# A change to a kernel

A Trainium2 kernel in Tile. Each change is traced through the code before it is run; then its result is given, and at the end why.

## The inputs

From the reference program:

~~~python
kernel_name = 'mk_seq_postln_d1_jaxref_r4_fa05a4'
~~~

The reference program's inputs, by name, type and shape:

~~~text
L0_attn_x: float32 [8, 1024, 256]
L0_attn_Wq: float32 [256, 256]
L0_attn_bq: float32 [256]
L0_attn_Wk: float32 [256, 256]
L0_attn_bk: float32 [256]
L0_attn_Wv: float32 [256, 256]
L0_attn_bv: float32 [256]
L0_attn_Wo: float32 [256, 256]
L0_attn_bo: float32 [256]
L0_ffn_router_w0: float32 [256, 32]
L0_ffn_wg0: float32 [32, 256, 128]
L0_ffn_wu0: float32 [32, 256, 128]
L0_ffn_wd0: float32 [32, 128, 256]
L0_ffn_router_w1: float32 [256, 32]
L0_ffn_wg1: float32 [32, 256, 128]
L0_ffn_wu1: float32 [32, 256, 128]
L0_ffn_wd1: float32 [32, 128, 256]
~~~

## The kernel

This version passes the check below. Parts that the changes do not touch are left out, as marked.

~~~python
from collections import defaultdict
from contextlib import ExitStack, nullcontext
import numpy as np
import concourse.bass as bass
import concourse.tile as tile
from concourse import mybir
from concourse.bass import ds, ts
from concourse.masks import make_identity
from concourse._compat import with_exitstack
F32 = mybir.dt.float32
F32R = mybir.dt.float32r
BF16 = mybir.dt.bfloat16
I32 = mybir.dt.int32
U32 = mybir.dt.uint32
AF = mybir.ActivationFunctionType
ALU = mybir.AluOpType
AX = mybir.AxisListType
P = 128
B, L, D = 8, 1024, 256
H, DH = 16, 16
E, HID, TOPK = 32, 128, 2
NG = H // 4
NTB = L // P
NT = B * NTB
NV = B * 2 * NG
CAP = B * L
BLK = 128
NBLK = B * L * TOPK // BLK + E
LEVELS = (2, 4, 6, 7, 8)
DONE = {b: (b * L * TOPK + E * (BLK - 1)) // BLK for b in LEVELS}
EARLY = ((B - 1) * L * TOPK - E * (BLK - 1)) // BLK
RUN = NBLK - E // 2
NOWHERE = 1 << 22
EPS = 1e-5
SPB = 2 * NG * NTB
NS = B * SPB
LEAD = 5
FIRST = 3
DMA = 4
MAX, TABLES, TAIL, MAKE, SCATTER, PARTS = range(6)
RATES = {"pe": (0.28, 0.7), "dve": (0.14, 0.8), "act": (0.2, 0.8), "pool": (1.25, 1.5)}
LAST_RATES = {**RATES, "dve": (0.28, 0.8)}
END_RATES = {"pe": (0.4, 0.7), "dve": (1.0, 1.0), "act": (0.3, 0.8), "pool": (1.25, 1.5)}
BLOCK_RATES = {"pe": (0.35, 0.7), "dve": (0.42, 0.8), "act": (0.4, 0.8), "pool": (0.31, 1.1)}
PINNED = True
KQ = 96
QPARTS = (0, 1, 2, 0, 1, 0)
KPARTS = (0, 0, 0, 1, 1, 2)
def bc(ap, axis, n):
    ap = ap.unsqueeze(axis)
    shape = list(ap.shape)
    shape[axis] = n
    return ap.to_broadcast(shape)
@with_exitstack
def postln_attn_moe_kernel(ctx: ExitStack, tc: tile.TileContext, x, xt, w, small, bo, wgu0, wd0, wgu1, wd1,
                           rope, out):
    nc = tc.nc
    PSUM = bass.MemoryType.PSUM
    const = ctx.enter_context(tc.tile_pool(name="const", bufs=1))
    dram = ctx.enter_context(tc.tile_pool(name="dram", bufs=1, space=bass.MemoryType.DRAM))
    xs = [dram.tile([E * CAP, D], F32, name=f"xs{g}") for g in range(2)]
    md = [dram.tile([E * CAP, 2], F32, name=f"md{g}") for g in range(2)]
    yk = [dram.tile([2 * B * L + NBLK * BLK, D], F32, name=f"yk{g}") for g in range(2)]
    yd = dram.tile([B * L, D], F32, name="yd")
    qd = [dram.tile([H, 2, 6, DH // 2, L], BF16, name=f"qd{i}") for i in range(2)]
    kd = [dram.tile([H, 2, 6, DH // 2, L], BF16, name=f"kd{i}") for i in range(2)]
    avd = [dram.tile([H, 32, L], F32, name=f"avd{i}") for i in range(2)]
    rzd = [dram.tile([P, 64], F32, name=f"rzd{i}") for i in range(2)]
    xv = x.rearrange("b l d -> (b l) d").rearrange("(t p) d -> p t d", p=P)
    ydv = yd.rearrange("(t p) d -> p t d", p=P)
    order = tc.keep_in_program_order
    def load(dst, src):
        return order(nc.sync.dma_start(dst, src))
    class InOrder:
        pinned = False
        def __init__(self, engine):
            self.engine, self.last = engine, {}
        def __getattr__(self, name):
            f = getattr(self.engine, name)
            def traced(*a, **k):
                i = f(*a, **k)
                self.last.pop("other", None)
                self.last["other"] = i.ins
                return order(i) if InOrder.pinned else i
            return traced
    pe, act, dve, gps = (InOrder(e) for e in (nc.tensor, nc.scalar, nc.vector, nc.gpsimd))
    def scatter_rows(kind, out, rows, src):
        last = [i for k, i in gps.last.items() if k != kind]
        with tc.issue_after(last[-1]) if last else nullcontext():
            ins = nc.gpsimd.indirect_dma_start(out=out[:, :], out_offset=bass.IndirectOffsetOnAxis(ap=rows, axis=0),
                                               in_=src, in_offset=None).ins
        gps.last.pop(kind, None)
        gps.last[kind] = ins
        return ins
    ident = const.tile([P, P], F32, name="ident")
    make_identity(nc, ident)
    epsc = const.tile([P, 1], F32, name="epsc")
    nc.vector.memset(epsc, EPS)
    iota_e = const.tile([P, E], F32, name="iota_e")
    nc.gpsimd.iota(iota_e, pattern=[[1, E]], base=0, channel_multiplier=0,
                   allow_small_or_imprecise_dtypes=True)
    iota_p = const.tile([P, 1], F32, name="iota_p")
    nc.gpsimd.iota(iota_p, pattern=[[1, 1]], base=0, channel_multiplier=1,
                   allow_small_or_imprecise_dtypes=True)
    count = const.tile([P, 2 * E], F32, name="count")
    nc.vector.memset(count, 0.0)
    make, attn, after, rest, final = (ExitStack() for _ in range(5))
    def pool(stack, name, bufs, side="left", **kw):
        return stack.enter_context(tc.tile_pool(name=name, bufs=bufs, side=side, **kw))
    t2, t4 = pool(rest, "t2", 3, "right"), pool(rest, "t4", 4, "right")
    t1, w4 = pool(after, "t1", 1, "right"), pool(after, "w4", 4, "right")
    a1, a2, a3 = (pool(attn, f"a{i}", i, "right") for i in (1, 2, 3))
    qs, ks, vt, free = [None] * 3, [None] * 3, [None] * 2, {}
    def ring(stack, i):
        r = pool(stack, f"ring{i}", 1, "right")
        qs[i] = r.tile([KQ + 3, 4, 512], BF16, name=f"qs{i}")
        ks[i] = r.tile([KQ + 3, 2, 4, 512], BF16, name=f"ks{i}")
    def values_of(stack, i):
        vt[i] = pool(stack, f"vt{i}", 1, "right").tile([P, NTB, H, DH + 1], F32, name=f"vt{i}")
    ring(attn, (NV - 1) % 3)
    values_of(attn, (B - 1) % 2)
    for step, what, i in ((NS - NTB, ring, (NV - 2) % 3), (NS - 2 * NTB, ring, (NV - 3) % 3),
                          (SPB * (B - 1), values_of, B % 2)):
        free[step] = ExitStack()
        what(free[step], i)
    wpool = pool(make, "wpool", 1)
    cs = wpool.tile([P, 2, L], F32, name="cs")
    wqT, wkT = ([wpool.tile([P, 2, 2, P], F32R, name=f"w{n}T{i}") for i in range(2)] for n in "qk")
    wvT = [wpool.tile([P, 2, D], F32R, name=f"wvT{i}") for i in range(2)]
    bqc = wpool.tile([P, 2], F32, name="bqc")
    bkc = wpool.tile([P, 2], F32, name="bkc")
    zero = wpool.tile([P, D], F32, name="zero")
    nowhere = wpool.tile([P, E, 2], F32, name="nowhere")
    identb = a1.tile([P, P], BF16, name="identb")
    nc.vector.tensor_copy(identb, ident)
    woT = [t1.tile([P, 2, D], F32R, name=f"woT{i}") for i in range(2)]
    wr = t1.tile([P, 2, 2 * E], F32, name="wr")
    bob = t1.tile([P, D], F32, name="bob")
    iota_k = t1.tile([P, 2], F32, name="iota_k")
    nc.gpsimd.iota(iota_k, pattern=[[1, 2]], base=0, channel_multiplier=0,
                   allow_small_or_imprecise_dtypes=True)
    onesb = t1.tile([P, P], BF16, name="onesb")
    nc.vector.memset(onesb, 1.0)
    before = t1.tile([P, P], BF16, name="before")
    nc.gpsimd.memset(before, 1.0)
    nc.gpsimd.affine_select(out=before, in_=before, compare_op=ALU.is_gt, fill=0.0, base=0,
                            pattern=[[1, P]], channel_multiplier=-1)
    iota_t = t1.tile([P, NT], F32, name="iota_t")
    nc.gpsimd.iota(iota_t, pattern=[[2 * P, NT]], base=0, channel_multiplier=2,
                   allow_small_or_imprecise_dtypes=True)
    p1 = pool(after, "p1", 3, space=PSUM)
    p2 = pool(attn, "p2", 2, space=PSUM)
    pa = pool(attn, "pa", 1, space=PSUM)
    w4k = pool(make, "w4k", 2)
    xp = pool(make, "xp", 2)
    rp = pool(make, "rp", 3)
    def ps2(name):
        return p2.tile([P, 2, 512], F32, tag="p2", name=name)
    def bank(name, dt=F32):
        return p1.tile([P, 512], dt, tag="p1", name=name)
    xin = {}
    def load_x(b, half):
        xin[b, half] = w4k.tile([P, 2, 512], F32, tag="xin", name=f"xin{b}_{half}")
        load(xin[b, half], xt[b, half])
    def split(hi, lo, src):
        nc.scalar.copy(hi, src)
        nc.vector.tensor_tensor(lo, src, hi, ALU.subtract)
    av = pa.tile([P, 512], F32, name="av")
    nc.vector.memset(av, 0.0)
    with tc.tile_pool(name="wload", bufs=1) as wl:
        wn = wl.tile([P, 4, 2, D], F32, name="wn")
        nc.scalar.dma_start(wn[:, 0:2], w[:, 0:2])
        for half in range(2):
            load_x(0, half)
        sm = wl.tile([P, 6], F32, name="sm")
        nc.scalar.dma_start(sm, small[:, 0:6])
        load(cs, rope)
        nc.scalar.dma_start(wn[:, 2:4], w[:, 2:4])
        bo1 = wl.tile([P, D], F32, name="bo1")
        load(bo1, bo.partition_broadcast(P))
        load(wr.rearrange("p c e -> p (c e)"), small[:, 6:])
        nc.vector.tensor_copy(bkc, sm[:, 0:2])
        nc.vector.tensor_copy(bqc, sm[:, 2:4])
        bvc = sm[:, 4:6]
        wof = wn[:, 3]
        for n, dst in enumerate((wkT, wqT, wvT, woT)):
            split(*(t if n >= 2 else t.rearrange("p c a m -> p c (a m)") for t in dst), wn[:, n])
        bvr = wl.tile([P, 2, P], F32, name="bvr")
        nc.vector.memset(bvr, 1.0)
        for c in range(2):
            nc.vector.tensor_scalar_mul(bvr[:, c, :], bvr[:, c, :], bvc[:, c : c + 1])
        ps = ps2("psbo")
        for c in range(2):
            nc.tensor.matmul(ps[:, 0, 0:D], bvr[:, c, :], wof[:, c, :], start=(c == 0), stop=(c == 1))
        nc.vector.tensor_tensor(bob, bo1, ps[:, 0, 0:D], ALU.add)
    for i in range(3):
        nc.gpsimd.memset(ks[i][KQ : KQ + 3], 1.0)
    for v in vt:
        nc.gpsimd.memset(v[:, :, :, DH:], 1.0)
    nc.gpsimd.memset(zero, 0.0)
    nc.gpsimd.memset(nowhere[:, :, 0], float(NOWHERE))
    nc.gpsimd.memset(nowhere[:, :, 1], 0.0)
    ptp = pool(make, "ptp", 6)
    def zeros(g, q):
        def first(a):
            return a.rearrange("(e n) d -> n e d", e=E)[0:P]
        load(first(xs[g])[:, ts(q, 8), :], bc(zero, 1, 8))
        if q == 0:
            load(first(md[g]), nowhere)
    xT, raw, pt = {}, {}, {}
    def products(out, lhs, rhs, part):
        steps = [(i, j, c) for i, j in ((0, 0), (0, 1), (1, 0)) for c in range(2)]
        for n, (i, j, c) in enumerate(steps):
            if n % part == 0:
                yield int(n > 0), dict(pe=0.64)
            pe.matmul(out, lhs(i, c), rhs(j, c), start=n == 0, stop=n == len(steps) - 1)
    def split_x(b, half, eng):
        x = xin.pop((b, half))
        hi, lo = xT[b, half] = [xp.tile([P, 2, 512], F32R, tag=f"xT{i}", name=f"xT{b}_{half}_{i}") for i in range(2)]
        for c in range(2):
            yield 1, dict(act=0.5)
            act.copy(hi[:, c, :], x[:, c, :])
        for c in range(2):
            yield 1, dict(pool=1.2)
            eng.tensor_tensor(lo[:, c, :], x[:, c, :], hi[:, c, :], ALU.subtract)
    def project_qk(b, op, half):
        r = raw[b, op, half] = rp.tile([P, 2, 512], F32, tag="raw", name=f"raw{b}_{op}_{half}")
        x = xT[b, half]
        w, bias = ((wqT, bqc), (wkT, bkc))[op]
        for a in range(2):
            yield 1, dict(bank=1)
            ps = bank(f"psqk{b}_{op}_{half}_{a}")
            yield from products(ps, lambda i, c: w[i][:, c, a, :], lambda j, c: x[j][:, c, :], 3)
            yield 0, dict(act=0.57, bank=-1)
            act.activation(r[:, a, :], ps, AF.Identity, bias=bias[:, a : a + 1])
    def project_v(b, half):
        x = xT[b, half]
        for t in (0, 2):
            yield 1, dict(bank=1)
            ps = bank(f"psv{b}_{half}_{t}").rearrange("p (t d) -> p t d", t=2)
            for k in range(2):
                yield k, {}
                yield from products(ps[:, k, :], lambda i, c: x[i][:, c, ts(t + k, P)], lambda j, c: wvT[j][:, c, :], 6)
            yield 0, dict(act=0.48, bank=-1)
            act.copy(vt[b % 2][:, ds(half * 4 + t, 2), :, 0:DH], ps.rearrange("p t (h i) -> p t h i", h=H))
    def rotate(b, op, half, eng):
        r = raw.pop((b, op, half))
        t = w4k.tile([P, 2, 512], F32, tag="rt", name=f"rt{b}_{op}_{half}")
        h, m, l = pt[b, op, half] = [ptp.tile([P, 2, 512], BF16, tag="pt", name=f"pt{b}_{op}_{half}_{i}")
                                     for i in range(3)]
        cos, sin = (cs[:, i, ts(half, 512)] for i in range(2))
        for dst, by in ((t, sin), (r, cos)):
            for a in range(2):
                yield 0, dict(pool=1.22)
                eng.tensor_tensor(dst[:, a, :], r[:, a, :], by, ALU.mult)
        for a, sign in ((0, ALU.subtract), (1, ALU.add)):
            for dst in (h, r):
                yield 0, dict(pool=1.22)
                eng.tensor_tensor(dst[:, a, :], r[:, a, :], t[:, 1 - a, :], sign)
        for dst, a, b in ((m, r, h), (r, r, h), (l, r, m)):
            yield 0, dict(pool=2.1)
            eng.tensor_tensor(dst, a, b, ALU.subtract)
    def store_parts(b, op, half, heads=range(H)):
        src = pt[b, op, half]
        dst, parts = ((qd, QPARTS), (kd, KPARTS))[op]
        rows = ds(heads.start * 8, len(heads) * 8)
        for i in sorted(range(6), key=lambda i: parts[i]):
            load(dst[b % 2][heads.start : heads.stop, half, i], src[parts[i]][rows].rearrange("p a t -> p (a t)"))
    def unit(v):
        b, i = divmod(v, 2 * NG)
        return b, *divmod(i, NG)
    def load_stack(v, op):
        b, half, g = unit(v)
        src, dst = ((qd, qs[v % 3]), (kd, ks[v % 3]))[op]
        for i in range(2) if op else (half,):
            load(dst[0:KQ, i] if op else dst[0:KQ],
                 src[b % 2][ts(g, 4), i].rearrange("h b i (a t) -> (b i a) h t", a=2))
    negm = {}
    def max_tile(m):
        v, k = divmod(m, 2 * NTB)
        t, j = divmod(k, 4)
        if k == 0:
            negm[v] = a2.tile([P, 4, NTB // 2], F32, tag="negm", name=f"negm{v}")
        ps = ps2(f"psm{v}_{k}")
        for c in range(2):
            pe.matmul(ps[:, c, :], qs[v % 3][0:KQ, j, ts(t, P)],
                      ks[v % 3][0:KQ, c, j, :], start=True, stop=True)
        dve.tensor_reduce(negm[v][:, j, t : t + 1], ps.rearrange("p a n -> p (a n)"), AX.X,
                          ALU.max, negate=True)
    def finish_max(v):
        yield 0, {}
        n = negm.pop(v)
        p = a2.tile([P, 3, 4, NTB // 2], BF16, tag="negp", name=f"negp{v}")
        yield 0, dict(dve=0.1)
        dve.tensor_copy(p[:, 0], n)
        yield 1, dict(dve=0.2)
        dve.tensor_tensor(p[:, 1], n, p[:, 0], ALU.subtract)
        dve.tensor_tensor(n, n, p[:, 0], ALU.subtract)
        yield 1, dict(dve=0.1)
        dve.tensor_tensor(p[:, 2], n, p[:, 1], ALU.subtract)
        yield 2, dict(pe=0.06, bank=1)
        ps = bank(f"psn{v}", BF16)[0:48, 0:P]
        pe.transpose(ps, p.rearrange("p s j t -> p (s j t)"), identb)
        yield 0, dict(act=0.16, bank=-1)
        nm = a2.tile([48, P], BF16, tag="nm", name=f"nm{v}")
        act.copy(nm, ps)
        load(qs[v % 3][KQ : KQ + 3].rearrange("s j (t p) -> s (j t) p", p=P), nm)
    es = {}
    def score(v, c, j, wide):
        if j == 0:
            es[v, c] = a3.tile([P, 4, 512], F32, tag="es", name=f"es{v}_{c}")
        if wide and j % 2:
            return
        n = 2 if wide else 1
        name = f"pss{v}_{c}_{j}"
        ps = ps2(name) if wide else bank(name).rearrange("p (n q) -> p n q", n=1)
        for i in range(n):
            pe.matmul(ps[:, i, :], ks[v % 3][:, c // 4, j + i, ts(c % 4, P)], qs[v % 3][:, j + i, :], start=True, stop=True)
        act.activation(es[v, c][:, j : j + n, :], ps, AF.Exp, scale=DH ** -0.5)
    def values(v, c):
        b, half, g = unit(v)
        e = es.pop((v, c))
        for j in range(4):
            pe.matmul(av[ds(32 * j, DH + 1), :], vt[b % 2][:, c, 4 * g + j, :], e[:, j, :],
                      start=(c == 0), stop=(c == NTB - 1))
    def keep_values(v, c):
        b, half, g = unit(v)
        if c == NTB - 1:
            ev = a2.tile([P, 512], F32, tag="ev", name=f"ev{v}")
            act.copy(ev, av)
            left["act"] = min(left["act"] - 0.48, 0)
            load(avd[b % 2][ts(g, 4), :, ts(half, 512)], ev)
    def inverse_std(eng, v, r, t, nb, mv):
        mean, var = mv[:, :, 0], mv[:, :, 1]
# ... lines 335 to 350 left out
    NH = NTB // 2
    S = 2 * NH
    def tail(b, half):
        nm = f"{b}_{half}"
        tiles = ds(b * NTB + half * NH, NH)
        def small(pool, shape, tag, dt=F32):
            return pool.tile(shape, dt, tag=tag, name=f"{tag}{nm}")
        side, on = (gps, "pool") if b < B - 1 else (dve, "dve")
        def cost(us):
            return {on: us * (2 if on == "pool" else 1)}
        copy, cp = (act.copy, "act") if b < B - 1 else (dve.tensor_copy, "dve")
        yield 0, {}
        src = avd[b % 2][:, :, ts(half, 512)]
        z = small(t1, [P, 64], "z")
        load(z, src[:, DH, :].rearrange("h (t n) -> h t n", n=64))
        w = small(w4, [P, 2, 512], "w4")
        for c in range(2):
            load(w[:, c, :], src[ts(c, 8), 0:DH, :])
        last = (b, half) == (B - 1, 1)
        keep = pool(final, "t2b", 1) if last else t2
        rows = small(keep, [P, NH, D], "rows")
        load(rows, xv[:, tiles, :])
        yield DMA, dict(dve=0.5)
        rz = rzd[half]
        dve.reciprocal(z, z)
        load(rz, z)
        rzb = small(w4, [P, 2, 512], "w4")
        for c in range(2):
            load(rzb[:, c, :], bc(rz.rearrange("(h t) n -> h (t n)", h=H)[ts(c, 8)], 1, DH))
        yield 1, dict(dve=1.2) if last else dict(pool=2.4)
        (dve if last else gps).tensor_tensor(rows, rows, bc(bob, 1, NH), ALU.add)
        ab = [small(w4, [P, 2, 512], "w4", F32R) for i in range(2)]
        for c in range(2):
            yield (2 * DMA, 1)[c], cost(0.6)
# ... lines 385 to 388 left out
        for c in range(2):
            yield 1, cost(0.6)
            side.tensor_tensor(ab[1][:, c, :], w[:, c, :], ab[0][:, c, :], ALU.subtract)
        st = small(t1, [P, NH, 6], "bst")
        mv = small(t1, [P, NH, 2], "mv")
        for t in (0, 2):
            yield 1, dict(bank=1)
            ps = bank(f"pso{nm}_{t}").rearrange("p (t d) -> p t d", t=2)
            for k in range(2):
                yield k, {}
                yield from products(ps[:, k, :], lambda i, c: ab[i][:, c, ts(t + k, P)], lambda j, c: woT[j][:, c, :], 6)
            yield 0, dict(dve=0.6, bank=-1)
            r = rows[:, t : t + 2, :]
# ... lines 402 to 405 left out
        for t in (0, 2):
            yield 0, dict(dve=0.2)
            for i in (t, t + 1):
                dve.bn_aggr(mv[:, i, :], st[:, i, :])
        v, r, t, nb = (small(t1, [P, NH], f"is{i}") for i in range(4))
        yield from inverse_std(dve, v, r, t, nb, mv)
        for t in range(NH):
            yield 1, dict(act=0.4)
            act.activation(rows[:, t, :], rows[:, t, :], AF.Identity, bias=nb[:, t : t + 1], scale=r[:, t : t + 1])
        load(ydv[:, tiles, :], rows)
        yT = small(w4, [P, 2, 512], "w4")
        for ic in range(2):
            yield 1, dict(pe=0.43, bank=1)
# ... lines 419 to 422 left out
            copy(yT[:, ic, :], ps)
        lg = small(t1, [P, NH, 2 * E], "lg")
        yield 1, dict(pe=0.86, bank=1)
        pl = bank(f"psl{nm}")[:, 0 : NH * 2 * E]
        for t in range(NH):
            for ic in range(2):
                pe.matmul(pl[:, ts(t, 2 * E)], yT[:, ic, ts(t, P)], wr[:, ic, :], start=(ic == 0), stop=(ic == 1))
        yield 0, {cp: 0.3, "bank": -1}
        copy(lg.rearrange("p t e -> p (t e)"), pl)
        lg = lg.rearrange("p t (g e) -> p (t g) e", g=2)
        m = small(t1, [P, S], "rm")
        yield 1, dict(dve=0.34)
        dve.tensor_reduce(m, lg, AX.X, ALU.max)
# ... lines 436 to 444 left out
        dve.tensor_tensor(lg, lg, bc(m, 2, E), ALU.mult)
        m8 = small(t1, [P, S, 8], "m8")
        i8 = small(t1, [P, S, 8], "i8", U32)
        for s0 in (0, NH):
            yield 0, dict(dve=0.41)
            for s in range(s0, s0 + NH):
                dve.max(m8[:, s, :], lg[:, s, :])
        for s0 in (0, NH):
            yield 0, dict(dve=0.41)
            for s in range(s0, s0 + NH):
                dve.max_index(i8[:, s, :], m8[:, s, :], lg[:, s, :])
        ix = small(t1, [P, NH, 2, 2], "ix")
        mt = small(keep if last else t4, [P, NH, 2, 2, 2], "mt")
        yield 1, dict(dve=0.1, pool=0.8)
        dve.tensor_copy(ix, i8[:, :, 0:2].rearrange("p (t g) k -> p t g k", g=2))
        for g in range(2):
            gps.tensor_tensor(mt[:, :, g, :, 0], bc(iota_t[:, tiles], 2, 2), bc(iota_k, 1, NH), ALU.add)
            gps.tensor_scalar_mul(mt[:, :, g, :, 1],
                                        m8[:, :, 0:2].rearrange("p (t g) k -> p t g k", g=2)[:, :, g, :], 0.5)
        oh = small(t1, [P, NH, 2, 2, E], "oh")
        yield 0, dict(dve=0.6)
        dve.tensor_tensor(oh.rearrange("p t g k e -> p (t g k) e"), bc(ix.rearrange("p t g k -> p (t g k)"), 2, E),
                          bc(iota_e, 1, 4 * NH), ALU.is_equal)
        oh = oh.rearrange("p t g k e -> p (t g) k e")
        c = small(t1, [P, NH, 2 * E], "rc", BF16)
        cum = small(t1, [P, NH + 1, 2 * E], "rcum", BF16)
        yield 1, dict(dve=0.4)
        dve.tensor_tensor(c.rearrange("p t (g e) -> p (t g) e", g=2), oh[:, :, 0, :], oh[:, :, 1, :], ALU.add)
# ... lines 473 to 482 left out
        pe.matmul(total, onesb, cum[:, NH, :], start=True, stop=True)
        r = small(t1, [P, NH, 2 * E], "rr")
        yield 0, dict(dve=0.5, bank=-1)
        dve.tensor_tensor(r, flat.rearrange("p (t e) -> p t e", t=NH), bc(count, 1, NH), ALU.add)
        dve.tensor_tensor(count, count, total, ALU.add)
        yield 1, cost(0.6)
        side.tensor_tensor(oh, oh, bc(r.rearrange("p t (g e) -> p (t g) e", g=2), 2, 2), ALU.mult)
        rk = small(t1, [P, NH * 4], "rk")
        spos = small(keep if last else t4, [P, NH * 4], "spos", I32)
        yield 1, dict(dve=0.6)
        dve.tensor_reduce(rk, oh.rearrange("p s k e -> p (s k) e"), AX.X, ALU.add)
# ... lines 494 to 500 left out
    def scatter(b, rows, mt, spos, groups):
        yield 1, {}
        for g in groups:
            for dst, name in ((xs, "rows"), (md, "meta")):
                for t in range(NH):
                    for k in range(2):
                        yield (t == 0 and k == 0), dict(pool=1.04)
                        i = (t * 2 + g) * 2 + k
                        sca = scatter_rows("rows", dst[g], spos[:, i : i + 1],
                                           rows[:, t, :] if dst is xs else mt[:, t, g, k, :])
                        tc.declare_no_dep(sca, group=f"{name}{g}", reason="each row has a slot of its own")
                        tc.add_to_no_dep_group(f"{name}{g}", sca)
# ... lines 513 to 516 left out
    upto, same = (t1.tile([E2, E2], F32, name=n) for n in ("upto", "same"))
    grp = t1.tile([E2, 2, P], F32, name="grp")
    iota_b, ind, pos = (t1.tile([E2, NBLK], F32, name=n) for n in ("iota_b", "ind", "pos"))
    base_e, round_up = (t1.tile([E2, 1], F32, name=n) for n in ("base_e", "round_up"))
    nc.gpsimd.memset(upto, 1.0)
    nc.gpsimd.affine_select(out=upto, in_=upto, compare_op=ALU.is_ge, fill=0.0, base=0,
                            pattern=[[1, E2]], channel_multiplier=-1)
    nc.gpsimd.memset(upto[0:E, E:E2], 0.0)
    nc.gpsimd.memset(grp, 0.0)
    nc.gpsimd.memset(same, 0.0)
    for g in range(2):
        nc.gpsimd.memset(grp[ts(g, E), g, :], 1.0)
        nc.gpsimd.memset(same[ts(g, E), ts(g, E)], 1.0)
    nc.gpsimd.iota(iota_b, pattern=[[1, NBLK]], base=0, channel_multiplier=0,
                   allow_small_or_imprecise_dtypes=True)
    nc.gpsimd.iota(base_e, pattern=[[1, 1]], base=0, channel_multiplier=CAP,
                   allow_small_or_imprecise_dtypes=True)
    nc.vector.tensor_scalar_add(base_e[E:E2], base_e[E:E2], float(-E * CAP))
    nc.vector.memset(round_up[0:E], 0.0)
    nc.vector.memset(round_up[E:E2], float(BLK - 1))
    table, used = {}, []
    def numbers(nm, what, src, n, row, dst):
        yield 1, dict(pe=0.5, bank=1)
        ps = bank(f"pst{nm}{what}")[:, 0 : 2 * NBLK].rearrange("p (g n) -> p g n", g=2)
        for g in range(len(dst)):
            pe.matmul(ps[:, g, 0:n], grp[:, g, :], src[:, 0:n], start=True, stop=True)
        yield 0, dict(dve=0.5, bank=-1)
        for g, (d, i) in enumerate(dst):
            dve.tensor_scalar(d, ps[row, g, i:n], *{"e": (1.0 / CAP, 0.0), "r": (1.0, 0.0), "o": (1.0, float(BLK))}[what],
                              op0=ALU.mult, op1=ALU.add)
    def tables(level):
        last = level == len(LEVELS) - 1
        cols = t1.tile([E2, 8], F32, tag="cols", name=f"cols{level}")
        cnt, nb, ends, first, off, lim = (cols[:, i : i + 1] for i in range(6))
        nbi = t1.tile([E2, 1], I32, tag="nbi", name=f"nbi{level}")
        upto_now = t1.tile([E2, 1], F32, tag=f"used{level % 2}", name=f"used{level}")
        t, i, p = (t1.tile([E2, NBLK], F32, tag=f"r{i}", name=f"r{level}_{i}") for i in range(3))
# ... lines 554 to 599 left out
            dve.tensor_tensor(pos, pos, t, ALU.subtract)
            yield 0, dict(dve=0.6)
            dve.scalar_tensor_tensor(pos, ind, float(-BLK), pos, op0=ALU.mult, op1=ALU.add)
            yield 0, dict(dve=0.6)
            dve.tensor_scalar(i, ind, base_e, None, op0=ALU.mult)
            dve.tensor_tensor(t, i, t, ALU.add)
            def places(tab, row):
                return [(tab[row, EARLY:NBLK], EARLY), (tab[row, NBLK : 2 * NBLK], 0)]
            for what, src, tab, row in (("e", i, table["br"], slice(0, 1)), ("r", t, table["br"], slice(32, 33)),
                                        ("o", pos, table["o"], slice(0, P))):
                yield from numbers(level, what, src, NBLK, row, places(tab, row))
            yield 0, dict(dve=0.2)
            dve.tensor_copy(table["run"], table["o"][0:1, RUN : 2 * NBLK : NBLK])
    todo = defaultdict(list)
    def at(step, task):
        todo[step].append(task)
    flows, now = [], [-1 << 20]
    left = defaultdict(float, bank=1)
    def flow(priority, slot, gen):
        f = [priority, slot, {}, gen]
        flows.append(f)
        flows.sort(key=lambda f: f[0])
        advance(f, max(slot, now[0]))
    def advance(f, slot):
        try:
            gap, f[2] = next(f[3])
            f[1] = slot + gap
        except StopIteration:
            flows[:] = [i for i in flows if i is not f]
    def run(slot, rates):
        now[0] = slot
        for e, (rate, most) in rates.items():
            left[e] = min(left[e] + rate, most)
        while True:
            for f in list(flows):
                need = f[2]
                if need.get("bank", 0) > 0 and f[0] > MAX and flows[0][0] == MAX:
                    continue
                if f[1] <= slot and all(left[e] > 0 for e, t in need.items() if t > 0 and (f[0] > MAX or e == "bank")):
                    for e, t in need.items():
                        left[e] -= t
                    for e in ("dve", "act"):
                        left[e] += need.get("pe", 0)
                    advance(f, slot)
                    break
            else:
                return
    def make_parts(b, op, half):
        yield from rotate(b, op, half, gps)
        yield DMA // 2, {}
        store_parts(b, op, half)
        if (b, op, half) == (B - 1, 0, 1):
            make.close()
    def make_qkv(b):
        for half in range(2):
            yield from split_x(b, half, gps)
            yield 2, {}
        for op, half in ((1, 0), (1, 1), (0, 0), (0, 1)):
            yield from project_qk(b, op, half)
            flow(PARTS, 0, make_parts(b, op, half))
            if op == 0:
                yield from project_v(b, half)
    for b in range(1, B):
        s0 = SPB * (b - 1) if b > 1 else -NTB - LEAD
        for half in range(2):
            at(s0 - 10 + half, lambda b=b, h=half: load_x(b, h))
        at(s0 - 6 * (b > 1), lambda b=b: flow(MAKE, -1 << 20, make_qkv(b)))
    for step, stack in free.items():
        at(step, stack.close)
    for v in range(2, NV):
        for op in (1, 0):
            at(NTB * (v - 2) + (FIRST if v % (2 * NG) == 0 else 0), lambda v=v, o=op: load_stack(v, o))
    for v in range(NV):
        at(NTB * v - LEAD - 1, lambda v=v: flow(MAX, 2 * (NTB * v - LEAD), finish_max(v)))
    for b in range(B):
        for half in range(2):
            step = SPB * b + NG * NTB * (half + 1) + 1
            at(step, lambda b=b, h=half, s=step: flow(TAIL, 2 * s, tail(b, h)))
    def through(gen):
        for _ in gen:
            pass
    for half in range(2):
        through(split_x(0, half, nc.vector))
    for op, half in ((1, 0), (1, 1), (0, 0), (0, 1)):
        through(project_qk(0, op, half))
        through(rotate(0, op, half, nc.gpsimd if (op, half) == (0, 1) else nc.vector))
    for half in range(2):
        through(project_v(0, half))
    for op, half, n in ((1, 0, 4), (1, 1, 4), (1, 0, H), (0, 0, 4)):
        store_parts(0, op, half, range(4) if n == 4 else range(4, H))
    for op in (1, 0):
        load_stack(0, op)
    for op, half in ((1, 1), (0, 0)):
        store_parts(0, op, half, range(4, H))
    for op in (1, 0):
        load_stack(1, op)
    store_parts(0, 0, 1)
    for i in range(8):
        g, q = divmod(i, 4)
        at(8 * i, lambda g=g, q=q: zeros(g, q))
    weights = ((wgu0, wd0), (wgu1, wd1))
    wts = [[None, None], [None, None]]
    def open_weights(stack, g, i, side):
        shape, n = (([P, E, 2, 2, HID], 2), ([P, E, D], 4))[i]
        t = wts[g][i] = pool(stack, f"we{g}_{i}", 1, side).tile(shape, F32, name=f"we{g}_{i}")
        if i == 0:
            t = t.rearrange("p e i j f -> p e (i j f)")
        return [lambda q=q: load(t[:, ts(q, n)], weights[g][i][:, ts(q, n)]) for q in range(E // n)]
    mp, ex = {}, [ExitStack() for _ in range(2)]
    st, expert, row0 = {}, {}, {}
    xload = []
    AHEAD = 4
    def registers(engine, row, g, n, top, into, after):
        with tc.issue_after(after) if after is not None else nullcontext():
            _, v = nc.values_load_multi_w_load_instructions(
                table["br"][row : row + 1, ds(g * NBLK + n, AHEAD)], engines=[engine], min_val=0, max_val=top,
                skip_runtime_bounds_check_because="the table holds no others")
        for i in range(AHEAD):
            into[g, n + i] = v[i]
    def fetch(g, n):
        if (g, n) in st:
            return
        if n % AHEAD == 0:
            registers(mybir.EngineType.SP, 32, g, n, E * CAP - BLK, row0, xload[-1] if xload and n != RUN else None)
        r0 = row0.pop((g, n))
        xb = mp[4].tile([P, D], F32, tag="xb", name=f"xb{g}_{n}")
        mb = mp[9].tile([P, 2], F32, tag="mb", name=f"mb{g}_{n}")
        for dst, src in ((xb, xs), (mb, md)):
            ld = load(dst, src[g][ds(r0, BLK), :])
            if g == 0 and n < EARLY:
                tc.declare_no_dep(ld.ins, group="late", reason="these blocks were full before")
                tc.add_to_no_dep_group("early", ld.ins)
        xload.append(ld.ins)
        st[g, n] = [xb, mb]
    def turn(g, n):
        xb, mb = st[g, n]
        ps = banks("px", f"px{g}_{n}")[:, 0 : 2 * BLK].rearrange("p (j n) -> p j n", j=2)
        for j in range(2):
            order(nc.tensor.transpose(ps[:, j, :], xb[:, j:D:2], ident))
        xbT = mp[2].tile([P, 2, BLK], F32, tag="xbT", name=f"xbT{g}_{n}")
        order(nc.vector.tensor_copy(xbT, ps))
        i = g * NBLK + n
        to = mp[9].tile([P, 1], I32, tag="to", name=f"to{g}_{n}")
        if g == 0 and n < EARLY:
            order(nc.vector.tensor_copy(to, mb[:, 0:1]))
        else:
            a = mp[2].tile([P, 1], F32, tag="a", name=f"a{g}_{n}")
            order(nc.vector.scalar_tensor_tensor(a, iota_p, table["o"][:, i : i + 1], table["far"],
                                                 op0=ALU.is_lt, op1=ALU.mult))
            order(nc.vector.tensor_tensor(a, a, mb[:, 0:1], ALU.add))
            order(nc.vector.scalar_tensor_tensor(to, iota_p, float(2 * B * L + n * BLK), a, op0=ALU.add, op1=ALU.min))
        st[g, n] = [xbT, mb, to]
    def up(g, n):
# ... lines 753 to 764 left out
        h = mp[2].tile([P, HID], F32, tag="h", name=f"h{g}_{n}")
        order(nc.scalar.activation(h, pgu[:, 0:HID], AF.Silu))
        order(nc.vector.tensor_tensor(h, h, pgu[:, HID : 2 * HID], ALU.mult))
        st[g, n].append(h)
    def turn_h(g, n):
        h = st[g, n][3]
        ps = banks("ph", f"ph{g}_{n}")[:, 0:BLK]
        order(nc.tensor.transpose(ps, h, ident))
        hT = mp[2].tile([P, BLK], F32, tag="hT", name=f"hT{g}_{n}")
        order(nc.scalar.copy(hT, ps))
        st[g, n].append(hT)
    def down(g, n):
        _, mb, to, _, hT = st.pop((g, n))
# ... lines 778 to 781 left out
        yb = mp[3].tile([P, D], F32, tag="yb", name=f"yb{g}_{n}")
# ... lines 783 to 790 left out
    BEFORE = 16
    def behind_run(g):
        return nc.values_load(table["run"][:, g : g + 1], min_val=0, max_val=BLK,
                              skip_runtime_bounds_check_because="a number of a block's rows")
    def group(g, between):
        def blocks(start, stop, between=lambda n: None):
            for n in range(start, stop + 7):
                for lag, stage in ((0, fetch), (5, up), (3, turn), (6, turn_h), (7, down)):
                    if start <= n - lag < stop:
                        stage(g, n - lag)
                between(n)
        more = []
        def also(n):
            if n == RUN - BEFORE:
                more.append(behind_run(g))
            between(n)
        blocks(0, RUN, also)
        for n in range(0):
            fetch(1, n)
        with tc.If(more[0] < BLK):
            gps.last.clear()
            blocks(RUN, NBLK)
        gps.last.clear()
        xload.clear()
    def open_tables():
        kp = pool(ctx, "kp", 1)
        table["far"] = kp.tile([P, 1], F32, name="far")
        nc.gpsimd.memset(table["far"], float(NOWHERE))
        table["br"] = kp.tile([33, 2 * NBLK], I32, name="br")
        table["run"] = kp.tile([1, 2], I32, name="run")
        table["o"] = kp.tile([P, 2 * NBLK], BF16, name="tab")
    def open_experts():
        for n in (2, 3, 4, 9):
            mp[n] = pool(ctx, f"m{n}", n)
        for i, part in enumerate(open_weights(ex[0], 0, 0, "left")):
            at(NS - 2 * SPB // NG + 2 + i, part)
    def open_down():
        for i, part in enumerate(open_weights(ex[0], 0, 1, "left")):
            at(NS - NTB + 2 + i // 2, part)
    at(SPB * (B - 1) + 1, open_tables)
# ... lines 831 to 833 left out
    def tasks(step):
        for task in todo.pop(step, []):
            task()
# ... lines 837 to 839 left out
    for step in range(-NTB - LEAD, NS + 1):
# ... lines 841 to 843 left out
        live = 0 <= step < NS
# ... lines 845 to 847 left out
        if live:
            assert c or v not in negm
            score(v, c, 0, not more)
        if more:
# ... lines 852 to 866 left out
    InOrder.pinned = False
    attn.close()
    one, own = ExitStack(), {}
    ring5 = pool(one, "ring", 5, space=PSUM)
    def banks(tag, name):
        if own:
            return own[tag].tile([P, 512], F32, tag=tag, name=name)
        return ring5.tile([P, 512], F32, tag="ring", name=name)
    parts = []
    def between(n):
        tasks(NS + 1 + n)
# ... lines 878 to 882 left out
        if n == EARLY:
            one.close()
            after.close()
            rest.close()
            for tag in ("px", "pg", "ph", "py"):
                own[tag] = pool(ctx, tag, 2, space=PSUM)
            parts.extend(open_weights(ex[1], 1, 0, "right"))
        if n > EARLY and not flows and wts[1][1] is None:
            final.close()
            parts.extend(open_weights(ex[1], 1, 1, "right"))
        if parts and n % 2:
            parts.pop(0)()
    group(0, between)
    ex[0].close()
    fp = ctx.enter_context(tc.tile_pool(name="fp", bufs=1))
    f3 = ctx.enter_context(tc.tile_pool(name="f3", bufs=6))
    f4 = ctx.enter_context(tc.tile_pool(name="f4", bufs=4))
    acc = fp.tile([P, NT, D], F32, name="acc")
    ov = out.rearrange("b l d -> (b l) d").rearrange("(t p) d -> p t d", p=P)
    CT = 2
    NF = NT // CT
    EVERY = 2.7
    LATE = NF // 2
    part = {}
    def rows_in(g, i, pool):
        if g == 0:
            load(acc[:, ts(i, CT), :], ydv[:, ts(i, CT), :])
        r = part[g, i] = pool.tile([P, CT, 2, D], F32, tag="r", name=f"r{g}_{i}")
        ld = load(r.rearrange("p t k d -> p t (k d)"),
                  yk[g][0 : 2 * B * L].rearrange("(t p k) d -> p t (k d)", p=P, k=2)[:, ts(i, CT), :])
        b = next(b for b in LEVELS if i * CT < b * NTB)
        if g and b < B:
            tc.declare_no_dep(ld.ins, group=f"behind{b}", reason="these tokens' rows are all of the blocks before")
            tc.add_to_no_dep_group(f"read{b}", ld.ins)
    def group_rows(i):
        return acc[:, ts(i, CT), :]
    def finish(i0, n):
        t0 = i0 * CT
        n *= CT
        mv = f4.tile([P, n, 2], F32, tag="mv", name=f"mvf{i0}")
        st = f4.tile([P, n, 6], F32, tag="bst", name=f"bstf{i0}")
# ... lines 924 to 929 left out
        v, r, t, nb = (f4.tile([P, n], F32, tag=f"is{k}", name=f"isf{i0}_{k}") for k in range(4))
# ... lines 931 to 936 left out
    def store(i):
        yield 0, {}
        load(ov[:, ts(i, CT), :], group_rows(i))
    S1 = now[0] + 16
    def pair(g, i, eng):
        r = part[g, i]
        paired.append((g, i))
        yield 0, dict(dve=0.6) if eng is dve else dict(pool=1.2)
        eng.tensor_tensor(r[:, :, 0, :], r[:, :, 0, :], r[:, :, 1, :], ALU.add)
    def add(g, i):
        yield 0, dict(dve=0.6)
        rows = group_rows(i)
        dve.tensor_tensor(rows, rows, part.pop((g, i))[:, :, 0, :], ALU.add)
        if g and i < LATE and i % 4 == 3:
            flow(TAIL, 0, finish(i - 3, 4))
    seq = [(1 + EVERY * i, 0, i) for i in range(NF)]
    for i in range(NF):
        b = next(b for b in LEVELS if i * CT < b * NTB)
        seq.append((max(DONE[b] + 8, EVERY * (i + 2) + 1), 1, i))
    seq = [(max(n, int(1 + EVERY * k)), g, i) for k, (n, g, i) in enumerate(sorted(seq))]
    behind = [(g, i) for n, g, i in seq if n > RUN + 5]
    paired = []
    def combine():
        for k, (n, g, i) in enumerate(seq):
            if (g, i) in behind:
                return
            yield max(0, S1 + n - now[0]), {}
            rows_in(g, i, f3)
            if k >= 2:
                yield from pair(*seq[k - 2][1:], gps)
            if k >= 3:
                yield from add(*seq[k - 3][1:])
    GROUP_RATES = {"dve": (0.75, 1.0), "act": (0.8, 1.0), "pool": (0.6, 1.3)}
    flow(MAKE, S1, combine())
    InOrder.pinned = True
    def between(n):
        run(S1 + n, GROUP_RATES)
    group(1, between)
    ex[1].close()
    fr = ctx.enter_context(tc.tile_pool(name="fr", bufs=NF - LATE))
    for g, i in behind:
        rows_in(g, i, fr)
    late = {}
    def moments(i):
        rows = group_rows(i)
        mv = late[i] = fr.tile([P, CT, 2], F32, tag="mv", name=f"mvl{i}")
        st = fr.tile([P, CT, 6], F32, tag="bst", name=f"bstl{i}")
        for j in range(CT):
            dve.bn_stats(st[:, j, :], rows[:, j, :])
        for j in range(CT):
            dve.bn_aggr(mv[:, j, :], st[:, j, :])
        act.activation(mv[:, :, 1], mv[:, :, 1], AF.Sqrt, bias=epsc)
    def norm(i):
        rows, mv = group_rows(i), late.pop(i)
        nb = fr.tile([P, CT], F32, tag="nb", name=f"nbl{i}")
        dve.reciprocal(mv[:, :, 1], mv[:, :, 1])
        dve.scalar_tensor_tensor(nb, mv[:, :, 0], -1.0, mv[:, :, 1], op0=ALU.mult, op1=ALU.mult)
        for j in range(CT):
            act.activation(rows[:, j, :], rows[:, j, :], AF.Identity, bias=nb[:, j : j + 1], scale=mv[:, j, 1:2])
    while flows:
        run(now[0] + 1, {e: (1.0, 1.0) for e in GROUP_RATES})
    for i in range(LATE, NF + 4):
        if i < NF and (1, i) not in paired:
            through(pair(1, i, gps))
        if LATE <= i - 1 < NF:
            if (1, i - 1) in part:
                through(add(1, i - 1))
            moments(i - 1)
        if LATE <= i - 2 < NF:
            norm(i - 2)
        if LATE <= i - 4:
            through(store(i - 4))
def rope_table():
    inv = np.float32(1.0) / np.float32(10000.0) ** (np.arange(0, DH, 2, dtype=np.float32) / np.float32(DH))
    freqs = np.outer(inv, np.arange(L, dtype=np.float32))
    rows = np.stack([np.cos(freqs), np.sin(freqs)], axis=1).astype(np.float32)
    return np.ascontiguousarray(np.tile(rows, (H, 1, 1)))
def kernel_arrays(inputs):
    def a(name):
        return np.asarray(inputs["L0_" + name])
    def columns(v):
        return v.reshape(H, 2, DH // 2).transpose(0, 2, 1).reshape(P, 2)
# ... lines 1019 to 1023 left out
    arrays = {
        "x": x,
        "xt": x.reshape(B, 2, 512, 2, P).transpose(0, 1, 4, 3, 2),
        "w": np.stack(w).transpose(2, 0, 1, 3),
        "small": np.concatenate([columns(a("attn_bk")), columns(a("attn_bq")), a("attn_bv").reshape(2, P).T,
                                 router.transpose(1, 0, 2, 3).reshape(P, 4 * E)], axis=1),
        "bo": a("attn_bo"),
    }
    for g in range(2):
        gu = np.stack([a(f"ffn_w{n}{g}").reshape(E, P, 2, HID) for n in "gu"], axis=1)
        arrays[f"wgu{g}"] = gu.transpose(2, 0, 1, 3, 4).reshape(P, E, 4 * HID)
        arrays[f"wd{g}"] = a(f"ffn_wd{g}").transpose(1, 0, 2)
    arrays["rope"] = rope_table()
    return {f"in_{name}": np.ascontiguousarray(v) for name, v in arrays.items()}
def kernel(**inputs):
    import concourse.bacc as _bacc
    from concourse.bass_utils import run_bass_kernel_spmd as _run
    nc = _bacc.Bacc("TRN2", target_bir_lowering=False, num_devices=1)
    arrays = kernel_arrays(inputs)
    args = [nc.dram_tensor(name, a.shape, mybir.dt.from_np(a.dtype), kind="ExternalInput").ap()
            for name, a in arrays.items()]
    args.append(nc.dram_tensor("out_0_dram", (B, L, D), F32, kind="ExternalOutput").ap())
    with tile.TileContext(nc) as tc:
        postln_attn_moe_kernel(tc, *args)
    r = _run(nc, [arrays], core_ids=[0])
    return r.results[0]["out_0_dram"]
~~~

## The check

Each version is built for the chip and then run in the instruction-level simulator with its race detector on. The run must end, and the outputs must be finite and agree with the reference within bounds. A version can fail by a data race, a semaphore race, a deadlock, NaN or inf, wrong values, a read of memory that it has not written, or a refusal by the build. The simulator fills memory that was never written with NaN and refuses most reads of bytes that still belong to an earlier tile. Tile gives a tile its slot at its first write; tiles of one tag take their slots in the order in which the code first writes them, while other ready work may be reordered; a deadlock over slots is found when the kernel is built.

## Change 1, to the kernel above

~~~diff
--- before.py
+++ after.py
@@ -167,24 +167,28 @@
         nc.vector.tensor_tensor(lo, src, hi, ALU.subtract)
     av = pa.tile([P, 512], F32, name="av")
     nc.vector.memset(av, 0.0)
-    with tc.tile_pool(name="wload", bufs=1) as wl:
-        wn = wl.tile([P, 4, 2, D], F32, name="wn")
-        nc.scalar.dma_start(wn[:, 0:2], w[:, 0:2])
-        for half in range(2):
-            load_x(0, half)
-        sm = wl.tile([P, 6], F32, name="sm")
-        nc.scalar.dma_start(sm, small[:, 0:6])
-        load(cs, rope)
-        nc.scalar.dma_start(wn[:, 2:4], w[:, 2:4])
-        bo1 = wl.tile([P, D], F32, name="bo1")
-        load(bo1, bo.partition_broadcast(P))
-        load(wr.rearrange("p c e -> p (c e)"), small[:, 6:])
-        nc.vector.tensor_copy(bkc, sm[:, 0:2])
-        nc.vector.tensor_copy(bqc, sm[:, 2:4])
+    wload = ExitStack()
+    wl = pool(wload, "wload", 1)
+    wn = wl.tile([P, 4, 2, D], F32, name="wn")
+    nc.scalar.dma_start(wn[:, 0:2], w[:, 0:2])
+    for half in range(2):
+        load_x(0, half)
+    sm = wl.tile([P, 6], F32, name="sm")
+    nc.scalar.dma_start(sm, small[:, 0:6])
+    load(cs, rope)
+    nc.scalar.dma_start(wn[:, 2:4], w[:, 2:4])
+    bo1 = wl.tile([P, D], F32, name="bo1")
+    load(bo1, bo.partition_broadcast(P))
+    load(wr.rearrange("p c e -> p (c e)"), small[:, 6:])
+    nc.vector.tensor_copy(bkc, sm[:, 0:2])
+    nc.vector.tensor_copy(bqc, sm[:, 2:4])
+    def split_weights(*which):
+        for n in which:
+            dst = (wkT, wqT, wvT, woT)[n]
+            split(*(t if n >= 2 else t.rearrange("p c a m -> p c (a m)") for t in dst), wn[:, n])
+    def output_bias():
         bvc = sm[:, 4:6]
         wof = wn[:, 3]
-        for n, dst in enumerate((wkT, wqT, wvT, woT)):
-            split(*(t if n >= 2 else t.rearrange("p c a m -> p c (a m)") for t in dst), wn[:, n])
         bvr = wl.tile([P, 2, P], F32, name="bvr")
         nc.vector.memset(bvr, 1.0)
         for c in range(2):
@@ -200,7 +204,6 @@
     nc.gpsimd.memset(zero, 0.0)
     nc.gpsimd.memset(nowhere[:, :, 0], float(NOWHERE))
     nc.gpsimd.memset(nowhere[:, :, 1], 0.0)
-    ptp = pool(make, "ptp", 6)
     def zeros(g, q):
         def first(a):
             return a.rearrange("(e n) d -> n e d", e=E)[0:P]
@@ -246,8 +249,12 @@
     def rotate(b, op, half, eng):
         r = raw.pop((b, op, half))
         t = w4k.tile([P, 2, 512], F32, tag="rt", name=f"rt{b}_{op}_{half}")
-        h, m, l = pt[b, op, half] = [ptp.tile([P, 2, 512], BF16, tag="pt", name=f"pt{b}_{op}_{half}_{i}")
-                                     for i in range(3)]
+        if b:
+            parts = [ptp.tile([P, 2, 512], BF16, tag="pt", name=f"pt{b}_{op}_{half}_{i}") for i in range(3)]
+        else:
+            both = [w4.tile([P, 2, 2, 512], BF16, tag="w4", name=f"pt{b}_{op}_{half}_{i}") for i in range(2)]
+            parts = [both[0][:, 0], both[0][:, 1], both[1][:, 0]]
+        h, m, l = pt[b, op, half] = parts
         cos, sin = (cs[:, i, ts(half, 512)] for i in range(2))
         for dst, by in ((t, sin), (r, cos)):
             for a in range(2):
@@ -661,7 +668,7 @@
                 yield from project_v(b, half)
     for b in range(1, B):
         s0 = SPB * (b - 1) if b > 1 else -NTB - LEAD
-        for half in range(2):
+        for half in range(2 if b > 1 else 0):
             at(s0 - 10 + half, lambda b=b, h=half: load_x(b, h))
         at(s0 - 6 * (b > 1), lambda b=b: flow(MAKE, -1 << 20, make_qkv(b)))
     for step, stack in free.items():
@@ -678,12 +685,19 @@
     def through(gen):
         for _ in gen:
             pass
+    split_weights(0, 1)
     for half in range(2):
         through(split_x(0, half, nc.vector))
-    for op, half in ((1, 0), (1, 1), (0, 0), (0, 1)):
+    for op, half in ((1, 0), (0, 0), (1, 1), (0, 1)):
         through(project_qk(0, op, half))
-        through(rotate(0, op, half, nc.gpsimd if (op, half) == (0, 1) else nc.vector))
+        if (op, half) == (0, 0):
+            split_weights(2, 3)
+        through(rotate(0, op, half, nc.gpsimd if (op, half) == (0, 0) else nc.vector))
+    output_bias()
+    wload.close()
+    ptp = pool(make, "ptp", 6)
     for half in range(2):
+        load_x(1, half)
         through(project_v(0, half))
     for op, half, n in ((1, 0, 4), (1, 1, 4), (1, 0, H), (0, 0, 4)):
         store_parts(0, op, half, range(4) if n == 4 else range(4, H))
~~~

### Trace

1. The hunks, in order.
   - `wload` becomes an ExitStack pool on the left side. The weight splits move into `split_weights`, and the `bob` computation moves into `output_bias` (tiles `bvr`, `bob`, PSUM tag `p2`).
   - `ptp = pool(make, "ptp", 6)` moves from before the projections to after `wload.close()`.
   - `rotate` for b = 0 takes its three BF16 parts from two tiles of tag `w4` (pool `w4`, 4 bufs) instead of three of tag `pt`.
   - `load_x(1, half)` leaves the `at` schedule and is called in the `project_v(0, half)` loop (tag `xin`, 2 bufs).
   - The start-up order of projections and rotations becomes (1,0), (0,0), (1,1), (0,1). Rotation (0,0) goes to GpSimd. The store loop below it is unchanged.

2. Weights. Do `project_qk` and `project_v` still read written bytes? `split_weights(0, 1)` writes `wkT` and `wqT` before the first projection. `split_weights(2, 3)` runs during the second trip, before `project_v` and any tail. `bkc` and `bqc` are copied from `sm` in place. `wn` and `sm` remain allocated until `wload.close()`, which follows `output_bias()`, the last reader in the code. Every name has its writer ahead of its first read.

3. `output_bias`. It reads `sm[:, 4:6]`, `wn[:, 3]` and `bo1`, and writes `bob`, whose first reader is `tail`. Its PSUM tile comes from `p2`, two bufs, with one TensorE group over 256 columns and one VectorE evacuation. Tile orders the matmuls and that read. Operands are as before, so nothing is exposed here.

4. Pool nesting. Left-side pools open as const, wpool, w4k, xp, rp, wload. Then wload closes and ptp opens in the freed range, as a stack allows. `rotate` touches `ptp` only when b is nonzero, and `make_qkv(1)` is consumed by flows after the assignment. At b = 0 the branch on `b` comes before the inner loop that rebinds `b`. No unbound name appears.

5. Shapes of the new parts. `[P, 2, 2, 512]` BF16 is 2·2·512·2 = 4096 bytes per partition. The tag's other tiles, `[P, 2, 512]` F32 or F32R, are also 4096 bytes, so the slot does not grow. `both[0][:, 0]`, `both[0][:, 1]` and `both[1][:, 0]` are `[P, 2, 512]`, which suits `rotate` and the `src[parts[i]][rows]` slicing. The half `both[1][:, 1]` is never written, and nobody reads it.

6. `load_x(1, half)`. Tag `xin` has 2 bufs, filled by x of batch 0 and popped by `split_x(0, half)`, whose copies and subtractions are the last readers. Both slots can be released without any later instruction on SP, and the pop in `split_x(1, half)` finds its key. These two loads do not block the SP queue.

7. Slots of tag `w4` during start-up. Each rotation at b = 0 needs two tiles, so four rotations need eight, against 4 slots. First writes run in code order:
   - (1,0): slots 0 and 1.
   - (0,0): slots 2 and 3.
   - (1,1): tiles five and six, needing released slots.
   - (0,1): tiles seven and eight.

   Rotation (0,0) running on GpSimd does not let (1,1) overtake it, because tiles of one tag are first written in code order.

8. When is a slot released? The last readers of the parts are the DMAs of `store_parts`, all issued through `load`, which is `order(nc.sync.dma_start(dst, src))` with `order = tc.keep_in_program_order`. So SP takes them in program order. The loop `((1, 0, 4), (1, 1, 4), (1, 0, H), (0, 0, 4))` gives this sequence:
   - S1: (1,0), heads 0 to 3.
   - S2: (1,1), heads 0 to 3.
   - S3: (1,0), heads 4 to 15.
   - S4: (0,0), heads 0 to 3.
   - then the stack loads of unit 0, then (1,1) and (0,0) for heads 4 to 15, then the stack loads of unit 1, then (0,1).

9. Could (1,1) get a slot before S2? Slots 0 and 1 hold h and m, and l, of (1,0). KPARTS is (0, 0, 0, 1, 1, 2), so every `store_parts` call reads all three parts, including l in slot 1. S3 reads heads 4 to 15 from both tiles, so neither slot is released before S3. Slots 2 and 3 hold (0,0), read by S4 and again by the later store of heads 4 to 15, so they are released later still. No slot is released by S1 alone.

10. Following the chain:
    - Rotation (1,1) writes h into `both[0]`, its first write, so it waits for a slot and hence for S3 at the earliest.
    - S3 is kept behind S2 on SP.
    - S2 reads h of (1,1), so it waits for rotation (1,1).

    That closes a cycle: rotation (1,1) → S3 → S2 → rotation (1,1). Is it only a matter of timing? It is not, since each link is a data dependency, a slot release or a kept program order, and none depends on speed.

11. Check of the same chain in the unchanged order. Six `pt` slots hold two rotations: (1,0) and (1,1) came first, so S1, S2 and S3 had all their data. (0,0) then took the slots S3 released, and S4 could follow. (0,1) took those of (1,1), released by its heads 4 to 15 store, which came before `store_parts(0, 0, 1)`. Two rotations of capacity sufficed because the store order matched the rotation order. Swapping (0,0) ahead of (1,1), with the store order untouched, takes that match away. Capacity is still two rotations (four slots at two each).

12. Other users of `w4` cannot help or interfere. The tails are queued later in the code and so come after these eight tiles. Tag `raw` has 3 bufs; a raw tile is last used by its own rotation (the l subtraction reads it), so the fourth projection waits only for the first rotation and adds no cycle. Tag `rt` has 2 bufs and is used by the rotation alone.

13. Other hazards are minor. The DMAs into `qd` and `kd` keep their destinations and readers, and Tile tracks the views of the shared `both` tiles. Left-out lines of `tail` do not bear on the start-up sequence.

14. Weighing. The cycle of step 10 is certain on every schedule that respects the kept SP order and the tag's first-write order. It is met when slots are assigned, ahead of any simulated value. The forecast is a deadlock over the `w4` slots, found while the kernel is built.

Verdict before the run: it deadlocks (chance of passing: 4 in 100).

### Result

The version deadlocked.

~~~text
DeadlockException: Deadlock detected!
Tile pt0_1_1_0_329 (needed by I-335, InstTensorTensor from kernel.py::266) is waiting for a slot of tag 'w4' of pool 'w4' (bufs=4); all of that tag's slots are held by pt0_0_0_0_298, pt0_0_0_1_299, pt0_1_0_0_263, pt0_1_0_1_264.
If the tiles on a line above must be live at the same time, raise bufs= for their tag or give some of them another tag.
  line 1060, in kernel: with tile.TileContext(nc) as tc:
~~~

## Trying a fix

Step 10 found it: the waiting tile pt0_1_1_0_329 is `both[0]` of rotation (1,1). The holders pt0_1_0_0_263 and pt0_1_0_1_264 await step 8's S3, kept behind S2; pt0_0_0_0_298 and pt0_0_0_1_299 await later stores still. Both stores of (1,0) must precede S2.

~~~diff
--- before.py
+++ after.py
@@ -700,5 +700,5 @@
         load_x(1, half)
         through(project_v(0, half))
-    for op, half, n in ((1, 0, 4), (1, 1, 4), (1, 0, H), (0, 0, 4)):
+    for op, half, n in ((1, 0, 4), (1, 0, H), (0, 0, 4), (1, 1, 4)):
         store_parts(0, op, half, range(4) if n == 4 else range(4, H))
     for op in (1, 0):
~~~

Both stores of (1,0) now wait only for that rotation and release two slots for (1,1). The (0,0) store for heads 4 to 15 releases two for (0,1), whose store is last on SP. Every store still precedes the stack load that reads it, and no space is added. The remaining risk is a fault after start-up, such as one from the moved `ptp` or `load_x`, which the deadlock hid; it looks small. Chance of passing: 88 in 100.

The patched version passed the check.

The run confirms that the reordered stores cure the deadlock for the check; the patched version was not run on a chip. The cure needs only S3 ahead of S2; the patch also moves S4 ahead of S2, which the deadlock does not require. The change stays whole. S2 loses its place ahead of S3 and S4. The try names the (0,0) store as the source of the slots for (0,1), which is not certain: (1,1)'s heads 4 to 15 store comes earlier on SP and also releases two. Either way rotation (0,1) waits for that store of (1,1); swapping `((1, 1), (0, 0))` would lift that, untested. "last on SP" holds for the start-up stores only: `zeros` loads follow. "must precede S2" is stricter than the need: with more slots, or with both stores of (0,0) ahead of S2 instead, (1,1) could get its two slots as well; neither was run.

## Why change 1 failed

A tile that needs a slot when all of its tag's slots are held waits for the last accessor of one of the holders; when the last accessor of every holder is a DMA kept behind one that reads the new tile, the wait is on itself. The rule comes from the code, and the message shows the holders. Before the change six `pt` slots held (1,0) and (1,1) first, so the first three stores had their data.

On a chip. The build stops while the instructions are being ordered, so no program exists and nothing reaches a chip.

The trace in hindsight. Steps 7 to 10 decided it, and they hold; the message confirms the waiting tile and all four holders. Step 13 set aside left-out lines of `tail`, and no finding rested on them. The first build stopped before the simulator could test the closed doubts on `wload`, `xin` and `bob`; the patched version keeps the `load_x(1, half)` calls, the deferred `output_bias()` and the place of `ptp` as changed, and passes.

To carry over. When a change reorders producers that share a tag's slots, moves them to another tag, or reorders their readers, count how many producers the slots hold and compare their order with the order kept among the readers that release them, here DMAs on SP. A DMA kept behind one that reads a tile still waiting for a slot closes a cycle when that tile needs the slot which the DMA releases.
